# A change to a kernel

A Trainium2 kernel in Tile for eight cores. Each change is traced through the code before it is run; then its result is given, and at the end why.

## The inputs

From the reference program:

~~~python
kernel_name = 'mk_adj_ffn_d1_adj_r2_a4f6fe'
~~~

The reference program's inputs, by name, type and shape, before any split over the cores:

~~~text
x: bfloat16 [32, 256, 128]
adj: bfloat16 [256, 256]
L0_gnn_W1: bfloat16 [256, 128]
L0_gnn_b1: bfloat16 [256]
L0_gnn_g1: bfloat16 [256]
L0_gnn_be1: bfloat16 [256]
L0_gnn_W2: bfloat16 [128, 256]
L0_gnn_b2: bfloat16 [128]
L0_gnn_g2: bfloat16 [128]
L0_gnn_be2: bfloat16 [128]
L0_ffn_Wg: bfloat16 [128, 8]
L0_ffn_bg: bfloat16 [8]
L0_ffn_W1: bfloat16 [8, 128, 256]
L0_ffn_b1: bfloat16 [8, 256]
L0_ffn_W2: bfloat16 [8, 256, 128]
L0_ffn_b2: bfloat16 [8, 128]
~~~

## The kernel

This version passes the check below.

~~~python
import concourse.bass as bass
import concourse.tile as tile
from concourse import library_config, mybir
from concourse.replica_groups import (
    PhysicalAddress,
    logical_to_physical_core_id,
    get_dma_mask_from_physical,
)
ACT = mybir.ActivationFunctionType
ALU = mybir.AluOpType
AX = mybir.AxisListType
F32 = mybir.dt.float32
BF16 = mybir.dt.bfloat16
PE = mybir.EngineType.PE
ACTE = mybir.EngineType.Activation
DVE = mybir.EngineType.DVE
POOL = mybir.EngineType.Pool
SP = mybir.EngineType.SP
EPS = 1e-5
E, D, H, P = 8, 128, 256, 128
def input_shard_spec():
    return {"x": (("core_a", "core_b", "hbm"), None, None)}
def kernel(tc: tile.TileContext, ins: dict, outs: list) -> None:
    nc = tc.nc
    out = outs[0]
    x = ins["x"]
    groups = [list(range(8))]
    GT = ((0, 1), (2, 3), (4, 5), (6, 7))
    SENDERS = (((1, 8),), ((1, 8),), ((1, 8),), ((1, 4), (4, 8)))
    with (
        tc.sbuf_pool(name="const", bufs=1) as cp,
        tc.sbuf_pool(name="work", bufs=1) as wp,
        tc.sbuf_pool(name="hbuf", bufs=5) as hp,
        tc.psum_pool(name="pacc", bufs=1) as pa,
    ):
        a_sb = cp.tile([P, 2, 256], BF16, name="a_sb")
        nc.scalar.dma_start(out=a_sb[:], in_=ins["adj"].rearrange("(p c) m -> p c m", c=2))
        x_sb = cp.tile([P, 8, D], BF16, name="x_sb")
        xh = [x_sb[:, 4 * h:4 * h + 4] for h in range(2)]
        for hf in range(2):
            nc.sync.dma_start(
                out=xh[hf].rearrange("p (b c) d -> p b c d", c=2),
                in_=x[2 * hf:2 * hf + 2].rearrange("b (p c) d -> p b c d", c=2),
            )
        gw1 = cp.tile([P, 2, D], BF16, name="gw1")
        nc.sync.dma_start(out=gw1[:], in_=ins["L0_gnn_W1"].rearrange("(k h) d -> h k d", k=2))
        gw2 = cp.tile([P, H], BF16, name="gw2")
        nc.sync.dma_start(out=gw2[:], in_=ins["L0_gnn_W2"][:, :])
        grow = cp.tile([6, P], BF16, name="grow")
        nc.sync.dma_start(out=grow[0:2], in_=ins["L0_gnn_g1"].rearrange("(k h) -> k h", k=2))
        nc.sync.dma_start(out=grow[2:4], in_=ins["L0_gnn_be1"].rearrange("(k h) -> k h", k=2))
        nc.sync.dma_start(out=grow[4:5], in_=ins["L0_gnn_g2"].rearrange("(o d) -> o d", o=1))
        nc.sync.dma_start(out=grow[5:6], in_=ins["L0_gnn_be2"].rearrange("(o d) -> o d", o=1))
        w1v = ins["L0_ffn_W1"].rearrange("e d h -> d e h")
        wg = cp.tile([P, E], BF16, name="wg")
        nc.sync.dma_start(out=wg[:], in_=ins["L0_ffn_Wg"][:, :])
        fw1 = cp.tile([P, E * H], BF16, name="fw1")
        nc.sync.dma_start(out=fw1[:].rearrange("d (e h) -> d e h", e=E), in_=w1v)
        fr0 = cp.tile([P, E * H], BF16, name="fr0")
        nc.sync.dma_start(out=fr0[:].rearrange("d (e h) -> d e h", e=E), in_=w1v[0:1].to_broadcast([P, E, H]))
        bgb = cp.tile([P, E], BF16, name="bgb")
        nc.sync.dma_start(out=bgb[:], in_=ins["L0_ffn_bg"].rearrange("(o e) -> o e", o=1).to_broadcast([P, E]))
        fw2 = cp.tile([P, E, 2, D], BF16, name="fw2")
        nc.sync.dma_start(out=fw2[:], in_=ins["L0_ffn_W2"].rearrange("e (k h) d -> h e k d", k=2))
        fb2 = cp.tile([P, D], BF16, name="fb2")
        nc.gpsimd.memset(fb2[:], 0.0)
        for r in range(2):
            nc.sync.dma_start(out=fb2[r:P:32], in_=ins["L0_ffn_b2"][4 * r:4 * r + 4])
        o_sb = [wp.tile([P, len(g) * D], BF16, name=f"o_sb{i}") for i, g in enumerate(GT)]
        gout = [wp.tile([P, 8, len(g) * D], BF16, name=f"gout{i}") for i, g in enumerate(GT)]
        with tc.manual_schedule(engines={PE, ACTE, DVE, POOL}):
            _body(tc, nc, ins, cp, wp, hp, pa, groups, GT, o_sb, a_sb, x_sb, xh, gw1, gw2, grow, wg, bgb, fw1, fr0, fw2, fb2)
        ov = out.rearrange("(r b) (p c) d -> p r b (c d)", r=8, c=2)
        with tc.collective(replica_groups=groups, shared_outs=[g[:] for g in gout], sems=len(GT) + 1) as cc:
            for arm in tc.SwitchCoreId([POOL, SP]):
                rank = arm.logical % 8
                if rank == 0:
                    phys = [logical_to_physical_core_id(arm.logical + r, arm.node_id_4) for r in range(8)]
                    num = [bin(get_dma_mask_from_physical(p, arm.pa.phys)).count("1") for p in phys]
                    cc.wait_entry_barrier(synchronizes=[g[:] for g in gout])
                    for g in range(len(GT)):
                        nc.sync.dma_start(out=ov[:, 0, g], in_=o_sb[g][:])
                        for h, (lo, hi) in enumerate(SENDERS[g]):
                            cc.wait_inc(cc.sems[g + h], sum(num[lo:hi]), acquire=[gout[g][:, lo:hi]])
                            nc.sync.dma_start(out=ov[:, lo:hi, g], in_=gout[g][:, lo:hi])
                else:
                    tgt = logical_to_physical_core_id(arm.logical - rank, arm.node_id_4)
                    pa0 = PhysicalAddress.from_phys(tgt, node_id=arm.node_id_4)
                    mask = get_dma_mask_from_physical(arm.pa.phys, tgt)
                    for g in range(len(GT)):
                        cc.remote_dma(
                            gout[g][:, rank], o_sb[g][:], remote_sem=cc.sems[g + (g == 3 and rank >= 4)],
                            pid=pa0.pnc, routing_id=pa0.rid, dma_engine_mask=mask,
                        )
def _body(tc, nc, ins, cp, wp, hp, pa, groups, GT, o_sb, a_sb, x_sb, xh, gw1, gw2, grow, wg, bgb, fw1, fr0, fw2, fb2):
    ones = cp.tile([P, P], F32, name="ones")
    nc.vector.memset(ones[:], 1.0)
    ones_bf = cp.tile([P, P], BF16, name="ones_bf")
    nc.vector.memset(ones_bf[:], 1.0)
    eps_t = cp.tile([P, 1], F32, name="eps_t")
    nc.vector.memset(eps_t[:], EPS)
    junk1 = cp.tile([P, 1], F32, name="junk1")
    nc.scalar.activation(junk1[:], eps_t[:], ACT.Abs_reciprocal_sqrt)
    ident_f = cp.tile([P, P], F32, name="ident_f")
    nc.gpsimd.affine_select(out=ident_f[:], in_=ones[:], pattern=[[-1, P]], compare_op=ALU.is_equal, fill=0.0, base=0, channel_multiplier=1)
    ident = cp.tile([P, P], BF16, name="ident")
    nc.gpsimd.affine_select(out=ident[:], in_=ones_bf[:], pattern=[[-1, P]], compare_op=ALU.is_equal, fill=0.0, base=0, channel_multiplier=1)
    mhalf = cp.tile([P, 4], F32, name="mhalf")
    nc.vector.memset(mhalf[:], -0.5)
    st_c = wp.tile([P, 8], F32, name="st_c")
    sg = wp.tile([P, 8], F32, name="sg")
    u_c = wp.tile([P, 4], F32, name="u_c")
    rsum = wp.tile([P, 2, 4], F32, name="rsum")
    for z in (st_c, sg, u_c, rsum):
        nc.vector.memset(z[:], 0.0)
    def rowsel(K, name):
        t = cp.tile([8 * K, K], F32, name=name)
        nc.vector.tensor_reduce(out=t[:], in_=ident_f[0:8 * K, 0:8 * K].rearrange("p (r j) -> p j r", j=K), axis=AX.X, op=ALU.add)
        return t
    s8 = rowsel(8, "s8")
    sel1 = cp.tile([64, 4], F32, name="sel1")
    s4 = rowsel(4, "s4")
    sel2 = cp.tile([32, 2], F32, name="sel2")
    s2 = wp.tile([64, 2], F32, name="s2")
    nc.vector.tensor_reduce(out=s2[:, 0:1], in_=s8[:, 0:4], axis=AX.X, op=ALU.add)
    nc.vector.tensor_reduce(out=s2[:, 1:2], in_=s8[:, 4:6], axis=AX.X, op=ALU.add)
    nc.vector.tensor_scalar_mul(sel1[:, 1:4:2], s8[:, 6:8], 0.125)
    nc.vector.tensor_scalar_mul(s4[:, 0:2], s4[:, 0:2], 1.0 / 16)
    nc.vector.tensor_scalar_mul(sel1[:, 0:4:2], s2[:], 1.0 / 8192)
    nc.vector.scalar_tensor_tensor(out=sel2[:], in0=s4[:, 2:4], scalar=1.0 / 8192, in1=s4[:, 0:2], op0=ALU.mult, op1=ALU.add)
    xn2 = [wp.tile([P, len(g), D], BF16, name=f"xn2_{i}") for i, g in enumerate(GT)]
    for t in xn2:
        nc.gpsimd.memset(t[:, :, 0:1], 1.0)
    msk = [wp.tile([P, len(g), P], BF16, name=f"mask{i}") for i, g in enumerate(GT)]
    st1 = wp.tile([8, P], F32, name="st1")
    gat1 = wp.tile([64, P], F32, name="gat1")
    st2 = wp.tile([4, P], F32, name="st2")
    gat2 = wp.tile([32, P], F32, name="gat2")
    bank0 = pa.tile([P, 4, D], F32, name="bank0")
    bank1 = pa.tile([P, 2, D], F32, name="bank1")
    bankz = pa.tile([P, 2 * D + 8 * E], F32, name="bankz")
    zps = bankz[:, 2 * D:].rearrange("p (t e) -> p t e", t=8)
    where = {2: (bank0, 0), 3: (bank0, 1), 4: (bank0, 2), 5: (bank0, 3), 0: (bank1, 0), 1: (bank1, 1), 6: (bankz, 0), 7: (bankz, 1)}
    bank0f = bank0[:].rearrange("p t d -> p (t d)")
    bank1f = bank1[:].rearrange("p t d -> p (t d)")
    def toks(ts):
        b, i = where[ts[0]]
        f = b[:] if b is bankz else b[:].rearrange("p t d -> p (t d)")
        return f[:, i * D:(i + len(ts)) * D]
    def tok(t):
        return toks((t,))
    def warm(n, cols=512, dst=None):
        dst = bank0f if dst is None else dst
        for _ in range(n):
            nc.tensor.matmul(dst[:, 0:cols], lhsT=ones_bf[:], rhs=ones_bf[:].unsqueeze(1).to_broadcast([P, cols // P, P]), start=True, stop=True, skip_group_check=True)
    def resid(t, n, first):
        nc.tensor.matmul(toks(tuple(range(t, t + n))), lhsT=ident[:], rhs=x_sb[:, t:t + n], start=first, stop=False, skip_group_check=True)
    with tc.psum_pool(name="p1", bufs=1) as pp:
        def sm(shape, dt, name):
            return pp.tile(shape, dt, name=name, tag="s", bufs=1)
        def hb(shape, dt, name):
            return pp.tile(shape, dt, name=name, tag="h", bufs=4)
        mv = [wp.tile([P, 4, 2], F32, name=f"mv{h}") for h in range(2)]
        rstd = [wp.tile([P, 4], F32, name=f"rstd{h}") for h in range(2)]
        nm = [wp.tile([P, 4], F32, name=f"nm{h}") for h in range(2)]
        xs = [[wp.tile([P, D], BF16, name=f"xs{h}_{i}") for i in range(4)] for h in range(2)]
        lns = [wp.tile([P, 4, 6], F32, name=f"lns{h}") for h in range(2)]
        def bns(h, i):
            nc.vector.bn_stats(out=lns[h][:, i], in_=xh[h][:, i])
        def bna(h):
            for i in range(4):
                nc.vector.bn_aggr(out=mv[h][:, i], in_=lns[h][:, i])
        def ln1_rstd(h):
            nc.scalar.activation(rstd[h][:], mv[h][:, :, 1], ACT.Abs_reciprocal_sqrt, bias=eps_t[:, 0:1])
        def ln1_nm(h):
            nc.vector.scalar_tensor_tensor(out=nm[h][:], in0=mv[h][:, :, 0], scalar=-1.0, in1=rstd[h][:], op0=ALU.mult, op1=ALU.mult)
        def ln1_tile(h, i, eng):
            sc = rstd[h][:, i:i + 1]
            if eng == ACTE:
                nc.scalar.activation(xs[h][i][:], xh[h][:, i], ACT.Identity, bias=nm[h][:, i:i + 1], scale=sc)
            else:
                (nc.vector if eng == DVE else nc.gpsimd).tensor_scalar(out=xs[h][i][:], in0=xh[h][:, i], scalar1=mv[h][:, i, 0:1], scalar2=sc, op0=ALU.subtract, op1=ALU.mult)
        warm(7)
        a0 = wp.tile([P, 2, 256], BF16, name="a0")
        nc.gpsimd.affine_select(out=a0[:], in_=a_sb[:], pattern=[[1, 2], [-1, 256]], compare_op=ALU.not_equal, fill=0.0, base=0, channel_multiplier=2)
        cm = cp.tile([P, P], BF16, name="cm")
        nc.gpsimd.tensor_scalar(out=cm[:], in0=ident_f[:], scalar1=1.0 / P, scalar2=None, op0=ALU.subtract)
        gwt = wp.tile([P, 4, P], BF16, name="gwt")
        gwf = wp.tile([P, 4, P], F32, name="gwf")
        rs = wp.tile([P, 2], F32, name="rs")
        ajunk = wp.tile([P, 512], BF16, name="ajunk")
        ajunk2 = wp.tile([P, 256], BF16, name="ajunk2")
        for i in range(4):
            bns(0, i)
        nc.scalar.activation(ajunk[:, 0:256], a_sb[:, 0], ACT.Identity, accum_out=rs[:, 0:1])
        nc.scalar.activation(ajunk2[:], a_sb[:, 1], ACT.Identity, accum_out=rs[:, 1:2])
        bna(0)
        ln1_rstd(0)
        bns(1, 0)
        bns(1, 1)
        ps_cs = sm([P, 2], F32, "ps_cs")
        av = a0[:].rearrange("p c (q k) -> p c k q", k=2)
        for c in range(2):
            for c2 in range(2):
                nc.tensor.matmul(ps_cs[:, c:c + 1], lhsT=av[:, c2, c], rhs=ones_bf[:, 0:1], start=(c2 == 0), stop=(c2 == 1))
        deg = wp.tile([P, 2], F32, name="deg")
        nc.vector.tensor_add(deg[:], rs[:], ps_cs[:])
        dinv = wp.tile([P, 2], F32, name="dinv")
        nc.scalar.activation(dinv[:], deg[:], ACT.Abs_reciprocal_sqrt, bias=ones[:, 0:1])
        for m in msk:
            nc.gpsimd.memset(m[:], 0.0)
        ps_w = hb([P, 2, P], BF16, "ps_w")
        for k in range(2):
            nc.tensor.transpose(ps_w[:, k], gw1[:, k], ident[:])
        warm(2, 256)
        ln1_nm(0)
        ln1_tile(0, 0, DVE)
        dd = [wp.tile([P, P], BF16, name=f"dd{c}") for c in range(2)]
        for c in range(2):
            nc.vector.tensor_scalar(out=dd[c][:], in0=ident[:], scalar1=dinv[:, c:c + 1], scalar2=None, op0=ALU.mult)
        nc.scalar.copy(gwt[:, 0:2], ps_w[:])
        ln1_tile(0, 3, ACTE)
        for i in range(2, 4):
            bns(1, i)
        bna(1)
        ln1_tile(0, 1, DVE)
        ln1_tile(0, 2, DVE)
        nc.scalar.copy(gwf[:, 0], gwt[:, 0])
        aw = a_sb[:].rearrange("p c (q k) -> p c k q", k=2)
        ps_at = [hb([P, 2, P], F32, f"ps_at{c}") for c in range(2)]
        at = [wp.tile([P, 256], BF16, name=f"at{c}") for c in range(2)]
        for c in range(2):
            for c2 in range(2):
                nc.tensor.matmul(ps_at[c][:, c2], lhsT=aw[:, c2, c], rhs=dd[c2][:], start=True, stop=(c2 != c))
                if c2 == c:
                    nc.tensor.matmul(ps_at[c][:, c2], lhsT=ident[:], rhs=dd[c2][:], start=False, stop=True)
            nc.scalar.activation(at[c][:].rearrange("p (k q) -> p k q", k=2), ps_at[c][:], ACT.Identity, scale=dinv[:, c:c + 1])
            if c == 0:
                ln1_rstd(1)
        ln1_nm(1)
        ps_gw = sm([P, 14], F32, "ps_gw")
        nc.tensor.matmul(ps_gw[:, 0:6], lhsT=grow[:], rhs=ident[0:6, 0:6], start=True, stop=True)
        nc.tensor.matmul(ps_gw[:, 6:14], lhsT=cm[:], rhs=wg[:], start=True, stop=True)
        aggT = wp.tile([P, 4, 256], BF16, name="aggT")
        gb = wp.tile([P, 14], F32, name="gb")
        ps_agg = [hb([P, 256], F32, f"ps_agg{b}") for b in range(4)]
        ps_h = [[None, None], [None, None]]
        s12 = wp.tile([P, 2, 6], F32, name="s12")
        def agg(b):
            for c in range(2):
                nc.tensor.matmul(ps_agg[b][:], lhsT=xs[b // 2][2 * (b % 2) + c][:], rhs=at[c][:], start=(c == 0), stop=(c == 1))
        def agg_out(b):
            if b % 2 == 0:
                nc.scalar.activation(aggT[:, b], ps_agg[b][:], ACT.Identity, accum_out=sg[:, b:b + 1])
            else:
                nc.vector.tensor_scalar(out=aggT[:, b], in0=ps_agg[b][:], scalar1=1.0, scalar2=0.0, op0=ALU.mult, op1=ALU.add, accum_out=sg[:, b:b + 1])
        def h1(q):
            for k in (1, 0):
                ps_h[k][q] = hb([P, 512], F32, f"ps_h{k}{q}")
                nc.tensor.matmul(ps_h[k][q][:], lhsT=gwt[:, k], rhs=aggT[:, 2 * q:2 * q + 2].rearrange("p b n -> p (b n)"), start=True, stop=True)
        def h1_stat(q):
            nc.scalar.activation(ajunk[:], ps_h[0][q][:], ACT.Square, accum_out=st_c[:, 4 + q:5 + q])
            nc.vector.bn_stats(out=s12[:, q], in_=ps_h[1][q][:])
        agg(0)
        ln1_tile(1, 3, ACTE)
        agg_out(0)
        agg(1)
        ln1_tile(1, 0, DVE)
        ln1_tile(1, 1, DVE)
        ln1_tile(1, 2, DVE)
        agg_out(1)
        nc.vector.tensor_copy(gb[:], ps_gw[:])
        agg(2)
        agg(3)
        agg_out(2)
        agg_out(3)
        h1(0)
        h1_stat(0)
        h1(1)
        h1_stat(1)
        nc.vector.bn_aggr(out=st_c[:, 6:8], in_=s12[:].rearrange("p a s -> p (a s)"))
        nc.vector.scalar_tensor_tensor(out=st_c[:, 7:8], in0=st_c[:, 6:7], scalar=st_c[:, 6:7], in1=st_c[:, 7:8], op0=ALU.mult, op1=ALU.add)
        ps_s1 = sm([8, P], F32, "ps_s1")
        nc.tensor.matmul(ps_s1[:], lhsT=sg[:], rhs=gwf[:, 0], start=True, stop=False)
        warm(4, 256)
        nc.tensor.matmul(ps_s1[:], lhsT=st_c[:], rhs=ident_f[:], start=False, stop=True)
        nc.vector.tensor_copy(st1[:], ps_s1[:])
        with tc.collective(replica_groups=groups, shared_outs=[gat1[:]], sems=1) as cc:
            inc = cc.remote_dma_broadcast_einops(gat1[:], st1[:], remote_sem=cc.sems[0], repeat="R p f -> S (R p) f")
            cc.wait_inc(cc.sems[0], inc, acquire=[gat1[:]])
        fw1p = wp.tile([P, E * H], BF16, name="fw1p")
        wgc = wp.tile([P, 2 * E], BF16, name="wgc")
        nc.vector.tensor_copy(wgc[:, 0:E], gb[:, 6:14])
        ng = wp.tile([P, 5], F32, name="ng")
        nc.vector.tensor_scalar_mul(ng[:], gb[:, 0:5], -1.0)
        nc.vector.tensor_copy(ng[:, 1:2], gb[:, 1:2])
        nc.vector.tensor_tensor(out=wgc[:, E:], in0=gb[:, 6:14], in1=wgc[:, 0:E], op=ALU.subtract)
        nc.vector.tensor_tensor(out=fw1p[:, 0:1024], in0=fw1[:, 0:1024], in1=fr0[:, 0:1024], op=ALU.subtract)
        ps_wx = [bank1f.bitcast(BF16), bank0f.bitcast(BF16)]
        for k in range(2):
            nc.tensor.transpose(ps_wx[0][:, k * P:(k + 1) * P], gw2[:, k * P:(k + 1) * P], ident[:])
        nc.scalar.copy(gwt[:, 2:4].rearrange("p k d -> p (k d)"), ps_wx[0][:, 0:2 * P])
        nc.gpsimd.tensor_copy(gwf[:, 2:4], gwt[:, 2:4])
        xTr = wp.tile([P, 8, P], BF16, name="xTr")
        for t in range(8):
            nc.tensor.transpose(ps_wx[1][:, t * P:(t + 1) * P], x_sb[:, t], ident[:])
        nc.scalar.copy(xTr[:].rearrange("p t d -> p (t d)"), ps_wx[1])
        resid(6, 2, True)
        def zadd(t, lhsT):
            for j in range(2):
                nc.tensor.matmul(zps[:, t], lhsT=lhsT, rhs=wgc[:, j * E:(j + 1) * E], start=False, stop=False, skip_group_check=True)
        warm(2, 256, bank1f[:, 0:2 * D])
        def bn_head(ps, n, gam, name):
            v = wp.tile([P, n], F32, name=name + "v")
            if n == 1:
                nc.vector.tensor_scalar(out=v[:], in0=ps[:, 0:1], scalar1=ps[:, 0:1], scalar2=ps[:, 1:2], op0=ALU.mult, op1=ALU.subtract)
            else:
                nc.scalar.activation(v[:], ps[:, 0:n], ACT.Square)
                nc.vector.tensor_sub(v[:], v[:], ps[:, n:2 * n])
            r = wp.tile([P, n], F32, name=name + "r")
            nc.scalar.activation(r[:], v[:], ACT.Abs_reciprocal_sqrt, bias=eps_t[:, 0:1], scale=-1.0)
            gm = wp.tile([P, n], F32, name=name + "g")
            nc.vector.tensor_tensor(out=gm[:], in0=ps[:, 0:n], in1=gam, op=ALU.mult)
            return r, gm
        ps_g1 = sm([P, 4], F32, "ps_g1")
        nc.tensor.matmul(ps_g1[:], lhsT=gat1[:], rhs=sel1[:], start=True, stop=True)
        r1, gm1 = bn_head(ps_g1, 2, ng[:, 0:2], "b1")
        sc1 = wp.tile([P, 2], F32, name="sc1")
        t0 = wp.tile([P, 1], F32, name="t0")
        nt1 = wp.tile([P, 1], F32, name="nt1")
        nc.vector.tensor_mul(sc1[:], r1[:], gb[:, 0:2])
        nc.vector.scalar_tensor_tensor(out=t0[:], in0=r1[:, 0:1], scalar=gm1[:, 0:1], in1=gb[:, 2:3], op0=ALU.mult, op1=ALU.add)
        nc.vector.scalar_tensor_tensor(out=nt1[:], in0=r1[:, 1:2], scalar=gm1[:, 1:2], in1=gb[:, 3:4], op0=ALU.mult, op1=ALU.subtract)
        rl = [[wp.tile([P, 512], BF16, name=f"rl{k}{q}") for q in range(2)] for k in range(2)]
        nc.scalar.activation(rl[0][0][:], ps_h[0][0][:], ACT.Relu, bias=t0[:], scale=sc1[:, 0:1])
        nc.vector.tensor_scalar(out=rl[1][0][:], in0=ps_h[1][0][:], scalar1=sc1[:, 1:2], scalar2=nt1[:], op0=ALU.mult, op1=ALU.max)
        nc.scalar.activation(rl[0][1][:], ps_h[0][1][:], ACT.Relu, bias=t0[:], scale=sc1[:, 0:1], accum_out=rsum[:, 0, 2:3])
        nc.vector.scalar_tensor_tensor(out=rl[1][1][:], in0=ps_h[1][1][:], scalar=sc1[:, 1:2], in1=nt1[:].to_broadcast([P, 512]), op0=ALU.mult, op1=ALU.max, accum_out=rsum[:, 1, 2:3])
        for t in range(8):
            zadd(t, xTr[:, t])
        warm(5, 256, bank1f[:, 0:2 * D])
        ps_o = [hb([P, 512], F32, f"ps_o{q}") for q in range(2)]
        for q in range(2):
            for k in range(2):
                nc.tensor.matmul(ps_o[q][:], lhsT=gwt[:, 2 + k], rhs=rl[k][q][:], start=(k == 0), stop=(k == 1))
        so = wp.tile([P, 6], F32, name="so")
        nc.vector.bn_stats(out=so[:], in_=ps_o[0][:])
        nc.scalar.activation(ajunk[:], ps_o[1][:], ACT.Square, accum_out=u_c[:, 3:4])
        nc.vector.bn_aggr(out=u_c[:, 0:2], in_=so[:])
        nc.vector.scalar_tensor_tensor(out=u_c[:, 1:2], in0=u_c[:, 0:1], scalar=u_c[:, 0:1], in1=u_c[:, 1:2], op0=ALU.mult, op1=ALU.add)
        ps_s2 = sm([4, P], F32, "ps_s2")
        for k in range(2):
            nc.tensor.matmul(ps_s2[:], lhsT=rsum[:, k], rhs=gwf[:, 2 + k], start=(k == 0), stop=False)
        warm(1, 256, bank1f[:, 0:2 * D])
        nc.tensor.matmul(ps_s2[:], lhsT=u_c[:], rhs=ident_f[:], start=False, stop=True)
        nc.vector.tensor_copy(st2[:], ps_s2[:])
        with tc.collective(replica_groups=groups, shared_outs=[gat2[:]], sems=1) as cc:
            inc = cc.remote_dma_broadcast_einops(gat2[:], st2[:], remote_sem=cc.sems[0], repeat="R p f -> S (R p) f")
            cc.wait_inc(cc.sems[0], inc, acquire=[gat2[:]])
        nc.gpsimd.load_library(library_config._reserved_10)
        nc.vector.tensor_tensor(out=fw1p[:, 1024:], in0=fw1[:, 1024:], in1=fr0[:, 1024:], op=ALU.subtract)
        nc.sync.dma_start(out=fw1p[0:1, :], in_=ins["L0_ffn_b1"].rearrange("(o e) h -> o (e h)", o=1))
        resid(0, 2, True)
        resid(2, 4, True)
        wm = hb([P, 512], F32, "wm")
        warm(2, 256, wm[:])
        ps_g2 = sm([P, 2], F32, "ps_g2")
        nc.tensor.matmul(ps_g2[:], lhsT=gat2[:], rhs=sel2[:], start=True, stop=True)
        warm(6, 512, wm[:])
        r2, gm2 = bn_head(ps_g2, 1, ng[:, 4:5], "b2")
        sc2 = wp.tile([P, 1], F32, name="sc2")
        t2 = wp.tile([P, 1], F32, name="t2")
        nc.vector.scalar_tensor_tensor(out=t2[:], in0=r2[:], scalar=gm2[:], in1=gb[:, 5:6], op0=ALU.mult, op1=ALU.add)
        nc.vector.tensor_mul(sc2[:], r2[:], gb[:, 4:5])
        yT = [wp.tile([P, 256], BF16, name=f"yT{i}") for i in range(4)]
        def ymake(i):
            src = ps_o[i // 2][:, (i % 2) * 256:(i % 2) * 256 + 256]
            if i != 2:
                nc.scalar.activation(yT[i][:], src, ACT.Identity, bias=t2[:], scale=sc2[:])
            else:
                nc.vector.tensor_scalar(out=yT[i][:], in0=src, scalar1=sc2[:], scalar2=t2[:], op0=ALU.mult, op1=ALU.add)
        def yadd(i):
            for c in range(2):
                nc.tensor.matmul(tok(2 * i + c), lhsT=yT[i][:, c * P:(c + 1) * P], rhs=ident[:], start=False, stop=False, skip_group_check=True)
            for c in range(2):
                zadd(2 * i + c, yT[i][:, c * P:(c + 1) * P])
        mv2 = [wp.tile([P, len(g), 2], F32, name=f"mv2_{i}") for i, g in enumerate(GT)]
        rs2 = [wp.tile([P, len(g)], F32, name=f"rs2_{i}") for i, g in enumerate(GT)]
        ln2 = [wp.tile([P, len(g), 6], F32, name=f"ln2_{i}") for i, g in enumerate(GT)]
        def st_bn(g, lo, hi):
            for i in range(lo, hi):
                nc.vector.bn_stats(out=ln2[g][:, i], in_=tok(GT[g][i]))
        def st_ag(g):
            for i in range(len(GT[g])):
                nc.vector.bn_aggr(out=mv2[g][:, i], in_=ln2[g][:, i])
        ymake(0)
        ymake(2)
        yadd(0)
        yadd(2)
        ymake(1)
        ymake(3)
        yadd(1)
        st_bn(0, 0, 2)
        for i in range(2):
            nc.vector.bn_aggr(out=mv2[0][:, i], in_=ln2[0][:, i])
            nc.scalar.activation(rs2[0][:, i:i + 1], mv2[0][:, i, 1:2], ACT.Abs_reciprocal_sqrt, bias=eps_t[:, 0:1])
        nc.scalar.activation(junk1[:], eps_t[:], ACT.Gelu)
        yadd(3)
        warm(3, 512, wm[:])
    with tc.psum_pool(name="p2", bufs=1, reuse_waits="tile") as pp:
        def sm(shape, dt, name):
            return pp.tile(shape, dt, name=name, tag="t", bufs=1)
        xT = [wp.tile([P, len(g) * P], BF16, name=f"xT{i}") for i, g in enumerate(GT)]
        maskT = [wp.tile([P, len(g) * P], BF16, name=f"maskT{i}") for i, g in enumerate(GT)]
        mbc = [wp.tile([P, E, len(g) * P], BF16, name=f"mbc{i}") for i, g in enumerate(GT)]
        def ve_add(g):
            ve[g] = wp.tile([P, len(GT[g])], F32, name=f"ve{g}")
            nc.vector.tensor_scalar_add(ve[g][:], mv2[g][:, :, 1], EPS)
        def rs_pool(g):
            nc.gpsimd.tensor_tensor(out=rs2[g][:], in0=ve[g][:], in1=mhalf[:, 0:len(GT[g])], op=ALU.pow)
        top, sco, ve = {}, {}, {}
        def gate_score(g, part):
            n, t = len(GT[g]), GT[g][0]
            if part == 0:
                sco[g] = wp.tile([P, n, E], F32, name=f"sco{g}")
                if g == 0:
                    for i in range(n):
                        nc.vector.scalar_tensor_tensor(out=sco[g][:, i], in0=zps[:, t + i], scalar=rs2[g][:, i:i + 1], in1=bgb[:], op0=ALU.mult, op1=ALU.add)
                else:
                    nc.vector.tensor_tensor(out=sco[g][:], in0=zps[:, t:t + n], in1=rs2[g][:].unsqueeze(2).to_broadcast([P, n, E]), op=ALU.mult)
            else:
                nc.vector.tensor_tensor(out=sco[g][:], in0=sco[g][:], in1=bgb[:].unsqueeze(1).to_broadcast([P, n, E]), op=ALU.add)
        def gate_max(g):
            n = len(GT[g])
            top[g] = wp.tile([P, n, 8], F32, name=f"top{g}")
            for i in range(n):
                nc.vector.max(out=top[g][:, i], in_=sco[g][:, i])
        def gate_top(g):
            n = len(GT[g])
            nc.vector.tensor_tensor(
                out=msk[g][:].rearrange("p n (q s) -> p n q s", s=32)[:, :, :, 0:2], in0=sco[g][:].rearrange("p n (r q) -> p n q r", r=2),
                in1=top[g][:, :, 1:2].unsqueeze(3).to_broadcast([P, n, 4, 2]), op=ALU.is_ge)
        def gate_T(g):
            n = len(GT[g])
            ps_m = sm([P, n, P], BF16, f"ps_m{g}")
            for i in range(n):
                nc.tensor.transpose(ps_m[:, i], msk[g][:, i], ident[:])
            return ps_m
        def mask_bc(g, e):
            n, p = len(GT[g]) * P, 32 * (e % 4) + e // 4
            if e < NPOOL[g]:
                nc.gpsimd.partition_broadcast(mbc[g][:, e], maskT[g][p:p + 1, :], channels=P)
            else:
                nc.sync.dma_start(out=mbc[g][:, e], in_=maskT[g][p:p + 1, :].unsqueeze(1).to_broadcast([1, P, n]))
        def bias2(g):
            for i in range(len(GT[g])):
                nc.tensor.matmul(tok(GT[g][i]), lhsT=maskT[g][:, i * P:(i + 1) * P], rhs=fb2[:], start=False, stop=False, skip_group_check=True)
        steps = []
        for g, ts in enumerate(GT):
            w = 1 if len(ts) == 4 else 2
            steps += [(g, tuple(range(e, e + w))) for e in range(0, E, w)]
        PRE = (11, 12, 15)
        hgs, hms, pss, xcp = {}, {}, {}, []
        def up(s):
            g, es = steps[s]
            ps1 = pss[s]
            n = 512 // len(es)
            pv = ps1[:].rearrange("p a f -> p (a f)").rearrange("p (j k n) -> p j k n", k=2, n=n)
            for j, e in enumerate(es):
                for k in range(2):
                    nc.tensor.matmul(pv[:, j, k], lhsT=fw1p[:, e * H + k * P:e * H + (k + 1) * P], rhs=hms[s][:, j] if s in PRE else xT[g][:], start=True, stop=True)
        def mul(s):
            g, es = steps[s]
            n = 512 // len(es)
            if s in PRE:
                hms[s] = hp.tile([P, len(es), n], BF16, name="xm", tag="xm", bufs=len(PRE))
                nc.vector.tensor_tensor(
                    out=hms[s][:], in0=xT[g][:].unsqueeze(1).to_broadcast([P, len(es), n]), in1=mbc[g][:, es[0]:es[-1] + 1], op=ALU.mult)
                return
            hm = hp.tile([P, 1024], BF16, name="hm", tag="hm", bufs=16)
            m = mbc[g][:, es[0]:es[-1] + 1]
            nc.vector.tensor_tensor(
                out=hm[:].rearrange("p (j k n) -> p j k n", k=2, n=n), in0=hgs[s][:].rearrange("p (j k n) -> p j k n", k=2, n=n),
                in1=m.unsqueeze(2).to_broadcast([P, len(es), 2, n]), op=ALU.mult)
            hms[s] = hm[:].rearrange("p (j k n) -> p j k n", k=2, n=n)
        def down(s):
            g, es = steps[s]
            for i in range(len(GT[g])):
                for j, e in enumerate(es):
                    for k in range(2):
                        nc.tensor.matmul(tok(GT[g][i]), lhsT=hms[s][:, j, k, i * P:(i + 1) * P], rhs=fw2[:, e, k], start=False, stop=(e == E - 1 and k == 1), skip_group_check=True)
        def ln2_norm(g, i):
            nc.vector.tensor_scalar(out=xn2[g][:, i, 1:], in0=tok(GT[g][i])[:, 1:], scalar1=mv2[g][:, i, 0:1], scalar2=rs2[g][:, i:i + 1], op0=ALU.subtract, op1=ALU.mult)
        def ln2_T(g):
            n = len(GT[g])
            ps_x = sm([P, n, P], BF16, f"ps_x{g}")
            for i in range(n):
                nc.tensor.transpose(ps_x[:, i], xn2[g][:, i], ident[:])
            return ps_x
        vcopy, acopy = nc.vector.tensor_copy, nc.scalar.copy
        XC = (vcopy, vcopy, acopy, vcopy)
        MC = (vcopy, vcopy, vcopy, acopy)
        NPOOL = (4, 3, 4, 3)
        pend = {}
        def up_alloc(s):
            if s not in pss:
                pss[s] = pp.tile([P, 2, 512], F32, name=f"ps1_{s}", tag="b", bufs=2)
        def gelu(s):
            hg = hp.tile([P, 1024], BF16, name="hg", tag="hg", bufs=16)
            nc.scalar.activation(hg[:], pss[s][:].rearrange("p a f -> p (a f)"), ACT.Gelu)
            hgs[s] = hg
            if s in PRE:
                n = 512 // len(steps[s][1])
                hms[s] = hg[:].rearrange("p (j k n) -> p j k n", k=2, n=n)
        def evac(i):
            nc.scalar.copy(o_sb[i][:], toks(GT[i]))
        order = (
            "b10 n00 n01 b11 T0 sa0 xc0 ag1 mx0 up0 ve1 b20 pow1 tp0 b30 mT0 b21 ge0 up1 b31 ag2 mc0 ve2 n11 mk05 "
            "ge1 pow2 up2 sa1 n10 mk04 sb1 ag3 mk01 bias0 sa2 ge2 T1 mx1 mk07 up3 sb2 mk02 tp1 xc1 mx2 mk06 n20 "
            "mk00 mT1 ge3 up4 mc1 mk03 ve3 tp2 mk13 mu0 bias1 pow3 ge4 mT2 up5 mk15 mu1 mk11 dn0 mk16 ge5 mc2 n30 "
            "mk10 up6 mk17 mu2 mk12 dn1 mk27 ge6 mu3 mk22 dn2 mk14 mk21 sa3 n21 dn3 mk25 mu4 mk20 T2 up7 ev0 mk26 "
            "sb3 mu5 xc2 dn4 mk24 ge7 mx3 up8 tp3 dn5 mu7 ge8 mT3 up9 mu6 mc3 dn7 mu8 ge9 mk30 mk34 dn6 n31 mk23 "
            "mk33 up10 mu11 ev1 mk32 mk37 mu9 T3 up11 mk31 ge10 mk36 xc3 dn8 mu12 mk35 ge11 bias2 mu10 up12 dn9 "
            "ge12 up13 dn10 ge13 mu15 up14 dn11 mu13 ge14 up15 dn12 ev2 mu14 ge15 bias3 dn13 dn14 dn15 ev3 "
        )
        up_alloc(0)
        for tok_ in order.split():
            k = tok_.rstrip("0123456789")
            a = tok_[len(k):]
            if k in ("up", "ge", "mu", "dn"):
                s = int(a)
                if k == "up":
                    up_alloc(s)
                    up(s)
                elif k == "ge":
                    gelu(s)
                elif k == "mu":
                    mul(s)
                else:
                    down(s)
                continue
            g = int(a[0]) if a else 0
            if k == "b":
                st_bn(g, int(a[1]), int(a[1]) + 1)
            elif k == "ag":
                st_ag(g)
            elif k == "ve":
                ve_add(g)
            elif k == "pow":
                rs_pool(g)
            elif k == "n":
                ln2_norm(g, int(a[1]))
            elif k == "T":
                pend[k, g] = ln2_T(g)
            elif k == "xc":
                XC[g](xT[g][:].rearrange("p (i f) -> p i f", i=len(GT[g])), pend["T", g][:])
            elif k in ("sa", "sb"):
                gate_score(g, 0 if k == "sa" else 1)
            elif k == "mx":
                gate_max(g)
            elif k == "tp":
                gate_top(g)
            elif k == "mT":
                pend[k, g] = gate_T(g)
            elif k == "mc":
                MC[g](maskT[g][:].rearrange("p (i f) -> p i f", i=len(GT[g])), pend["mT", g][:])
            elif k == "bias":
                bias2(g)
            elif k == "mk":
                mask_bc(g, int(a[1]))
            elif k == "ev":
                evac(g)
~~~

## The check

Each version is built for the chip and then run in the instruction-level simulator with its race detector on. The run must end, and the outputs must be finite and agree with the reference within bounds. A version can fail by a data race, a semaphore race, a deadlock, NaN or inf, wrong values, a read of memory that it has not written, or a refusal by the build. The simulator fills memory that was never written with NaN and refuses most reads of bytes that still belong to an earlier tile. Tile gives a tile its slot at its first write; tiles of one tag take their slots in the order in which the code first writes them, while other ready work may be reordered; a deadlock over slots is found when the kernel is built.

## Change 1, to the kernel above

~~~diff
--- before.py
+++ after.py
@@ -373,16 +373,16 @@
         nc.vector.scalar_tensor_tensor(out=t2[:], in0=r2[:], scalar=gm2[:], in1=gb[:, 5:6], op0=ALU.mult, op1=ALU.add)
         nc.vector.tensor_mul(sc2[:], r2[:], gb[:, 4:5])
         yT = [wp.tile([P, 256], BF16, name=f"yT{i}") for i in range(4)]
-        def ymake(i):
-            src = ps_o[i // 2][:, (i % 2) * 256:(i % 2) * 256 + 256]
-            if i != 2:
-                nc.scalar.activation(yT[i][:], src, ACT.Identity, bias=t2[:], scale=sc2[:])
+        def ymake(i, lo, hi, eng):
+            o, c = yT[i][:, lo:hi], (i % 2) * 256
+            if eng == ACTE:
+                nc.scalar.activation(o, ps_o[i // 2][:, c + lo:c + hi], ACT.Identity, bias=t2[:], scale=sc2[:])
             else:
-                nc.vector.tensor_scalar(out=yT[i][:], in0=src, scalar1=sc2[:], scalar2=t2[:], op0=ALU.mult, op1=ALU.add)
-        def yadd(i):
-            for c in range(2):
+                nc.vector.tensor_scalar(out=o, in0=ps_o[i // 2][:, c + lo:c + hi], scalar1=sc2[:], scalar2=t2[:], op0=ALU.mult, op1=ALU.add)
+        def yadd(i, cs=(0, 1)):
+            for c in cs:
                 nc.tensor.matmul(tok(2 * i + c), lhsT=yT[i][:, c * P:(c + 1) * P], rhs=ident[:], start=False, stop=False, skip_group_check=True)
-            for c in range(2):
+            for c in cs:
                 zadd(2 * i + c, yT[i][:, c * P:(c + 1) * P])
         mv2 = [wp.tile([P, len(g), 2], F32, name=f"mv2_{i}") for i, g in enumerate(GT)]
         rs2 = [wp.tile([P, len(g)], F32, name=f"rs2_{i}") for i, g in enumerate(GT)]
@@ -393,19 +393,24 @@
         def st_ag(g):
             for i in range(len(GT[g])):
                 nc.vector.bn_aggr(out=mv2[g][:, i], in_=ln2[g][:, i])
-        ymake(0)
-        ymake(2)
-        yadd(0)
-        yadd(2)
-        ymake(1)
-        ymake(3)
-        yadd(1)
-        st_bn(0, 0, 2)
-        for i in range(2):
+        def stat0(i):
             nc.vector.bn_aggr(out=mv2[0][:, i], in_=ln2[0][:, i])
             nc.scalar.activation(rs2[0][:, i:i + 1], mv2[0][:, i, 1:2], ACT.Abs_reciprocal_sqrt, bias=eps_t[:, 0:1])
+        ymake(0, 0, P, ACTE)
+        ymake(2, 0, 2 * P, DVE)
+        yadd(0, (0,))
+        ymake(0, P, 2 * P, ACTE)
+        yadd(2)
+        ymake(3, 0, P, DVE)
+        yadd(0, (1,))
+        ymake(1, 0, 2 * P, ACTE)
+        yadd(3, (0,))
+        st_bn(0, 0, 1)
+        stat0(0)
+        yadd(1)
+        st_bn(0, 1, 2)
+        stat0(1)
         nc.scalar.activation(junk1[:], eps_t[:], ACT.Gelu)
-        yadd(3)
         warm(3, 512, wm[:])
     with tc.psum_pool(name="p2", bufs=1, reuse_waits="tile") as pp:
         def sm(shape, dt, name):
@@ -455,52 +460,49 @@
         def bias2(g):
             for i in range(len(GT[g])):
                 nc.tensor.matmul(tok(GT[g][i]), lhsT=maskT[g][:, i * P:(i + 1) * P], rhs=fb2[:], start=False, stop=False, skip_group_check=True)
-        steps = []
-        for g, ts in enumerate(GT):
-            w = 1 if len(ts) == 4 else 2
-            steps += [(g, tuple(range(e, e + w))) for e in range(0, E, w)]
-        PRE = (11, 12, 15)
+        steps = [(0, (i,), tuple(range(e, e + 4))) for i in range(2) for e in range(0, E, 4)]
+        steps += [(g, (0, 1), (e, e + 1)) for g in range(1, 4) for e in range(0, E, 2)]
+        PRE = (8, 13, 15)
         hgs, hms, pss, xcp = {}, {}, {}, []
         def up(s):
-            g, es = steps[s]
+            g, ts, es = steps[s]
             ps1 = pss[s]
             n = 512 // len(es)
             pv = ps1[:].rearrange("p a f -> p (a f)").rearrange("p (j k n) -> p j k n", k=2, n=n)
             for j, e in enumerate(es):
                 for k in range(2):
-                    nc.tensor.matmul(pv[:, j, k], lhsT=fw1p[:, e * H + k * P:e * H + (k + 1) * P], rhs=hms[s][:, j] if s in PRE else xT[g][:], start=True, stop=True)
+                    nc.tensor.matmul(pv[:, j, k], lhsT=fw1p[:, e * H + k * P:e * H + (k + 1) * P], rhs=hms[s][:, j] if s in PRE else xT[g][:, ts[0] * P:ts[0] * P + n], start=True, stop=True)
         def mul(s):
-            g, es = steps[s]
+            g, ts, es = steps[s]
             n = 512 // len(es)
             if s in PRE:
                 hms[s] = hp.tile([P, len(es), n], BF16, name="xm", tag="xm", bufs=len(PRE))
                 nc.vector.tensor_tensor(
-                    out=hms[s][:], in0=xT[g][:].unsqueeze(1).to_broadcast([P, len(es), n]), in1=mbc[g][:, es[0]:es[-1] + 1], op=ALU.mult)
+                    out=hms[s][:], in0=xT[g][:, ts[0] * P:ts[0] * P + n].unsqueeze(1).to_broadcast([P, len(es), n]), in1=mbc[g][:, es[0]:es[-1] + 1, ts[0] * P:ts[0] * P + n], op=ALU.mult)
                 return
             hm = hp.tile([P, 1024], BF16, name="hm", tag="hm", bufs=16)
-            m = mbc[g][:, es[0]:es[-1] + 1]
+            m = mbc[g][:, es[0]:es[-1] + 1, ts[0] * P:ts[0] * P + n]
             nc.vector.tensor_tensor(
                 out=hm[:].rearrange("p (j k n) -> p j k n", k=2, n=n), in0=hgs[s][:].rearrange("p (j k n) -> p j k n", k=2, n=n),
                 in1=m.unsqueeze(2).to_broadcast([P, len(es), 2, n]), op=ALU.mult)
             hms[s] = hm[:].rearrange("p (j k n) -> p j k n", k=2, n=n)
         def down(s):
-            g, es = steps[s]
-            for i in range(len(GT[g])):
+            g, ts, es = steps[s]
+            for i, t in enumerate(ts):
                 for j, e in enumerate(es):
                     for k in range(2):
-                        nc.tensor.matmul(tok(GT[g][i]), lhsT=hms[s][:, j, k, i * P:(i + 1) * P], rhs=fw2[:, e, k], start=False, stop=(e == E - 1 and k == 1), skip_group_check=True)
+                        nc.tensor.matmul(tok(GT[g][t]), lhsT=hms[s][:, j, k, i * P:(i + 1) * P], rhs=fw2[:, e, k], start=False, stop=(e == E - 1 and k == 1), skip_group_check=True)
         def ln2_norm(g, i):
             nc.vector.tensor_scalar(out=xn2[g][:, i, 1:], in0=tok(GT[g][i])[:, 1:], scalar1=mv2[g][:, i, 0:1], scalar2=rs2[g][:, i:i + 1], op0=ALU.subtract, op1=ALU.mult)
-        def ln2_T(g):
-            n = len(GT[g])
-            ps_x = sm([P, n, P], BF16, f"ps_x{g}")
-            for i in range(n):
-                nc.tensor.transpose(ps_x[:, i], xn2[g][:, i], ident[:])
+        def ln2_T(g, tiles=(0, 1)):
+            ps_x = sm([P, len(tiles), P], BF16, f"ps_x{g}_{tiles[0]}")
+            for i in tiles:
+                nc.tensor.transpose(ps_x[:, i - tiles[0]], xn2[g][:, i], ident[:])
             return ps_x
         vcopy, acopy = nc.vector.tensor_copy, nc.scalar.copy
-        XC = (vcopy, vcopy, acopy, vcopy)
-        MC = (vcopy, vcopy, vcopy, acopy)
-        NPOOL = (4, 3, 4, 3)
+        XC = (vcopy, vcopy, vcopy, acopy)
+        MC = (vcopy, vcopy, vcopy, vcopy)
+        NPOOL = (4, 3, 4, 4)
         pend = {}
         def up_alloc(s):
             if s not in pss:
@@ -510,18 +512,19 @@
             nc.scalar.activation(hg[:], pss[s][:].rearrange("p a f -> p (a f)"), ACT.Gelu)
             hgs[s] = hg
             if s in PRE:
-                n = 512 // len(steps[s][1])
+                n = 512 // len(steps[s][2])
                 hms[s] = hg[:].rearrange("p (j k n) -> p j k n", k=2, n=n)
         def evac(i):
             nc.scalar.copy(o_sb[i][:], toks(GT[i]))
         order = (
-            "b10 n00 n01 b11 T0 sa0 xc0 ag1 mx0 up0 ve1 b20 pow1 tp0 b30 mT0 b21 ge0 up1 b31 ag2 mc0 ve2 n11 mk05 "
-            "ge1 pow2 up2 sa1 n10 mk04 sb1 ag3 mk01 bias0 sa2 ge2 T1 mx1 mk07 up3 sb2 mk02 tp1 xc1 mx2 mk06 n20 "
-            "mk00 mT1 ge3 up4 mc1 mk03 ve3 tp2 mk13 mu0 bias1 pow3 ge4 mT2 up5 mk15 mu1 mk11 dn0 mk16 ge5 mc2 n30 "
-            "mk10 up6 mk17 mu2 mk12 dn1 mk27 ge6 mu3 mk22 dn2 mk14 mk21 sa3 n21 dn3 mk25 mu4 mk20 T2 up7 ev0 mk26 "
-            "sb3 mu5 xc2 dn4 mk24 ge7 mx3 up8 tp3 dn5 mu7 ge8 mT3 up9 mu6 mc3 dn7 mu8 ge9 mk30 mk34 dn6 n31 mk23 "
-            "mk33 up10 mu11 ev1 mk32 mk37 mu9 T3 up11 mk31 ge10 mk36 xc3 dn8 mu12 mk35 ge11 bias2 mu10 up12 dn9 "
-            "ge12 up13 dn10 ge13 mu15 up14 dn11 mu13 ge14 up15 dn12 ev2 mu14 ge15 bias3 dn13 dn14 dn15 ev3 "
+            "n00 b10 Tt0 n01 xt0 b11 up0 Y3 ag1 b21 y3 Tt1 ve1 ge0 up1 b20 pow1 sa0 ag2 mx0 xt1 ge1 tp0 ve2 n11 "
+            "mT0 pow2 up2 n10 mc0 sa1 mk02 mk05 ge2 T1 sb1 sa2 up3 mx1 xc1 mk01 mk06 tp1 sb2 bias0 mx2 ge3 mT1 "
+            "mk00 up4 mk07 tp2 mc1 n20 mk03 mk04 mT2 n21 ge4 bias1 mk10 up5 mc2 mk15 mu0 mk21 T2 bias2 mk24 ge5 "
+            "b31 up6 mk20 b30 mk26 xc2 dn0 mk11 mu2 ge6 mk16 mk12 up7 ag3 mu8 mk13 dn2 ve3 mu1 ge7 pow3 mk27 up8 "
+            "mu3 mk17 dn1 ge8 sa3 sb3 mk14 dn3 mx3 n30 up10 mk25 tp3 ev0 mu4 up9 mu5 mT3 dn4 ge9 mc3 n31 dn5 mk36 "
+            "mk32 mu7 ge10 mk33 T3 mk37 up11 mu6 mk22 mk34 dn7 xc3 mk23 ge11 mk35 mu13 dn6 mk30 mu10 up12 ev1 "
+            "mk31 mu9 up13 ge12 mu11 dn8 dn10 ge13 mu12 up14 mu15 dn11 ge14 dn9 up15 mu14 ev2 dn13 ge15 dn12 dn14 "
+            "dn15 bias3 ev3 "
         )
         up_alloc(0)
         for tok_ in order.split():
@@ -542,6 +545,14 @@
             g = int(a[0]) if a else 0
             if k == "b":
                 st_bn(g, int(a[1]), int(a[1]) + 1)
+            elif k == "Y":
+                ymake(3, P, 2 * P, DVE)
+            elif k == "y":
+                yadd(3, (1,))
+            elif k == "Tt":
+                pend[k, g] = ln2_T(0, (g,))
+            elif k == "xt":
+                XC[0](xT[0][:, g * P:(g + 1) * P], pend["Tt", g][:, 0])
             elif k == "ag":
                 st_ag(g)
             elif k == "ve":
~~~

### Trace

1. Hunks in order.
   - `ymake(i, lo, hi, eng)` writes a column range of `yT[i]` from `ps_o`. `yadd(i, cs)` adds single tokens.
   - The p1 tail is reordered with `stat0(i)`. `ymake(3, P, 2P)` and `yadd(3, (1,))` leave it.
   - `steps` become triples. Steps 0-3 are one token by four experts, and 4-15 are two tokens by two experts. `PRE` becomes (8, 13, 15).
   - `up`, `mul` and `down` slice `xT`, `mbc` and `tok` by `ts`. `ln2_T` takes tiles. XC, MC and NPOOL are altered.
   - `order` is new, with tokens Y, y, Tt and xt. Y3 reads `ps_o[1]` (pool p1, tag "h") inside the p2 block.

2. `ymake` ranges. i=0 gets 0:128 and 128:256 on ScalarE. i=2 gets 0:256 on VectorE, i=1 gets 0:256 on ScalarE, and i=3 gets 0:128 in p1 and 128:256 at Y3. For i=3, c=256, so Y3 reads `ps_o[1][:, 384:512]`, in bounds. Each VectorE form has one PSUM input and a bf16 SBUF output, which is legal. Every `yT` half has a writer before its `yadd`: `yadd(0,(0,))` after the first piece, `yadd(0,(1,))` after the second, `yadd(3,(0,))` after 0:128, y3 after Y3.

3. Statistics for group 0. `st_bn(0,0,1)` reads tok(0) after `yadd(0,(0,))`. `st_bn(0,1,2)` reads tok(1) after `yadd(0,(1,))`. `stat0` fills both columns of `rs2[0]`. The adds use `start=False` after the `resid` starts, so no second `first_mm` clears bits in bank0, bank1 or bankz. Token 7 sits in bankz at columns 256:512 and its `zps` row lies above that. y3 adds both once, before b31, ag3 and sa3. All eight tokens get their y exactly once.

4. PSUM space. `pa` holds 3 banks. p1 has "s" 1 + "h" 4. p2 has "t" 1 + "b" 2x2 = 4. 3+5 = 8 banks, the same as before.

5. Y3 after p1 has closed. Does an earlier p2 write destroy `ps_o[1]`? The text order is `Tt0 n01 xt0 b11 up0 Y3`, so Tt0 and up0 come first. The tile's release depends on all its accessors, and those include Y3. `reuse_waits="tile"` makes p2 wait by tile. If `ps1_0` covers the bank of `ps_o[1]`, up0 on TensorE must wait for Y3 on VectorE. Before Y3 the VectorE queue holds n00, b10, n01, xt0 and b11. None needs up0, since xt0 needs only Tt0, ahead of up0 on TensorE. That wait has no cycle.

6. The other placement: if "t" took the bank of `ps_o[1]`, Tt0 would wait for Y3 while xt0, ahead of Y3, waits for Tt0, which is a cycle. Tag "h" is used by ps_w, at0, at1, agg0-3, four ps_h, o0, o1, wm. Under plain rotation the last three would have indices 11, 12 and 13, and `ps_o[1]` would be in h slot 0. With "t" in the first or the last of the five banks, h slot 0 is neither of them. The allocator's layout is not printed, so this placement remains a risk, as does a builder check on using a tile after its pool closes.

7. Tag "t", one slot. Writers and readers in order are Tt0/xt0, Tt1/xt1, mT0/mc0, T1/xc1, mT1/mc1, mT2/mc2, T2/xc2, mT3/mc3, T3/xc3. Each reader is listed before the next writer, so there is no slot cycle. Keys `("Tt", g)` match in xt. `ps_x[:, i - tiles[0]]` gives index 0 for tile 1. xt1 writes `xT[0][:, 128:256]`, and up2 comes after it.

8. Tag "b", two slots. up0 ge0 up1 ge1 up2 ... ge8, then up10 and up9 are both live, then ge9 ge10 up11, ge11 up12 up13 ge12 ge13 up14 ge14 up15. There are never three live tiles. Sixteen `hg` tiles at most meet 16 buffers, and three `xm` meet 3.

9. Shapes. Step 0 has n=128, and `pv` is 4x2x128 = 1024 columns in two banks. Each matmul is a complete group, so clearing a neighbour's bits leaves finished data intact. Step 2 has ts=(1,): rhs is `xT[0][:,128:256]`, mask `mbc[0][:,0:4,128:256]`, and `down` has i=0, t=1, which reads hidden columns 0:128 into tok(1). Step 8 has ts=(0,1): n=256, columns 0:256, as before. Step 15 has experts 6 and 7 of group 3, also whole.

10. Masks before `mu`.
    - mu0 and mu2 need mk00-03, listed first. mu1 and mu3 need mk04-07, listed too.
    - mu4 10/11, mu5 12/13, mu6 14/15, mu7 16/17 are all earlier.
    - mu8 needs 20/21 and xc2, both earlier. mu9 22/23, mu10 24/25, mu11 26/27 hold.
    - mu12 30/31, mu13 32/33 with xc3, mu14 34/35, mu15 36/37 hold.
    - `PRE`: mu8<up8, mu13<up13, mu15<up15. Each other `mu` follows its `ge`.

11. Residual hazards. n10/n11 precede bias1 and dn4. n20/n21 precede bias2. n30/n31 precede dn12. ag1 follows b10 and b11, ag2 follows b21 and b20, ag3 follows b31 and b30. The pow results precede the norms and sa1-sa3. b10 and b11 read tokens 2 and 3 after `yadd(1)`.

12. Evacuations. ev0 follows dn0, dn2, dn1, dn3 and bias0. ev1 follows dn4, dn5, dn7, dn6. ev2 follows dn8, dn10, dn11, dn9. ev3 is last, after bias3. No expert is missed or repeated: 0-3 and 4-7 for each token of group 0, four pairs for the others.

13. Engines. NPOOL[3]=4 adds e=3 at partition 96, the same source partition already used for groups 0 and 2. XC[3] on ScalarE and MC[3] on VectorE read PSUM and write SBUF, which both may do. GpSimd gets no PSUM operand.

14. Weighing. Order, shapes, masks and slots close. The riskiest new access is Y3's read of `ps_o[1]` after the p1 block. What holds it is the per-tile release over all accessors together with `reuse_waits="tile"`, and VectorE can reach Y3 without up0. If that fails, a refusal, stale bytes or a slot cycle would follow. The forecast is a pass, with that reservation.

Verdict before the run: it passes the check (chance of passing: 60 in 100).

### Result

The version deadlocked.

~~~text
concourse.bass_interp.DeadlockException: Deadlock detected!
Core 0, ins I-517, BassTilePoolBoundary (release boundary of pool p1) from kernel.py::158 deadlocked waiting for instruction I-549, InstTensorScalarPtr from kernel.py::381 to complete in instruction I-517
Core 0, ins I-517, BassTilePoolBoundary (release boundary of pool p1) from kernel.py::158 deadlocked waiting for instruction I-3833, BassTileRelease from test.py::541 to start in instruction I-517
Core 0, ins I-518, BassTilePoolBoundary (alloc boundary of pool p2) from kernel.py::415 deadlocked waiting for instruction I-517, BassTilePoolBoundary (release boundary of pool p1) from kernel.py::158 to start in instruction I-518
Core 0, ins I-537, InstMatmult from kernel.py::500 deadlocked waiting for instruction I-518, BassTilePoolBoundary (alloc boundary of pool p2) from kernel.py::415 to complete in instruction I-537
Core 0, ins I-539, InstTensorCopy from kernel.py::555 deadlocked waiting for instruction I-518, BassTilePoolBoundary (alloc boundary of pool p2) from kernel.py::415 to complete in instruction I-539
Core 0, ins I-539, InstTensorCopy from kernel.py::555 deadlocked waiting for instruction I-537, InstMatmult from kernel.py::500 to complete in instruction I-539
Core 0, ins I-540, InstBNStats from kernel.py::392 deadlocked waiting for instruction I-539, InstTensorCopy from kernel.py::555 to start in instruction I-540
Core 0, ins I-541, InstMatmult from kernel.py::474 deadlocked waiting for instruction I-518, BassTilePoolBoundary (alloc boundary of pool p2) from kernel.py::415 to complete in instruction I-541
Core 0, ins I-541, InstMatmult from kernel.py::474 deadlocked waiting for instruction I-539, InstTensor
~~~

## Trying a fix

Step 5 trusted a per-tile wait, but the message shows a pool-wide one. I-517, the release boundary of p1, waits for I-549, the tensor_scalar of `ymake` at line 381, which is Y3's read of `ps_o[1]`. I-518, the alloc boundary of p2, waits for I-517, and I-537, the transpose of Tt0, waits for I-518. I-539, the copy of xt0, waits for I-537. I-540, the `bn_stats` of b11, waits for I-539 to start, and Y3 follows on the same VectorE queue, which closes the cycle. No bank placement is needed for it; the message is cut in I-541. The order entry `Y3` set this off. The fix puts the last access to `ps_o` before p1 closes. Y3 is the only such late access: y3 touches `yT[3]`, `bankz` and `wgc`, all outside p1, so it can stay.

~~~diff
--- before.py
+++ after.py
@@ -411,4 +411,5 @@
         st_bn(0, 1, 2)
         stat0(1)
+        ymake(3, P, 2 * P, DVE)
         nc.scalar.activation(junk1[:], eps_t[:], ACT.Gelu)
         warm(3, 512, wm[:])
@@ -518,5 +519,5 @@
             nc.scalar.copy(o_sb[i][:], toks(GT[i]))
         order = (
-            "n00 b10 Tt0 n01 xt0 b11 up0 Y3 ag1 b21 y3 Tt1 ve1 ge0 up1 b20 pow1 sa0 ag2 mx0 xt1 ge1 tp0 ve2 n11 "
+            "n00 b10 Tt0 n01 xt0 b11 up0 ag1 b21 y3 Tt1 ve1 ge0 up1 b20 pow1 sa0 ag2 mx0 xt1 ge1 tp0 ve2 n11 "
             "mT0 pow2 up2 n10 mc0 sa1 mk02 mk05 ge2 T1 sb1 sa2 up3 mx1 xc1 mk01 mk06 tp1 sb2 bias0 mx2 ge3 mT1 "
             "mk00 up4 mk07 tp2 mc1 n20 mk03 mk04 mT2 n21 ge4 bias1 mk10 up5 mc2 mk15 mu0 mk21 T2 bias2 mk24 ge5 "
@@ -546,6 +547,4 @@
             if k == "b":
                 st_bn(g, int(a[1]), int(a[1]) + 1)
-            elif k == "Y":
-                ymake(3, P, 2 * P, DVE)
             elif k == "y":
                 yadd(3, (1,))
~~~

VectorE now reads `ps_o[1]` right after the group 0 statistics, with every input ready and nothing of p2 before it. The p1 boundary can then release, so p2 and Tt0 can proceed. The split pieces, the late y3 and the new step order all stay. No tile or bank is added. The remaining risk is a fault later in `order` that the deadlock hid; its slots, masks and evacuations recount cleanly, so a pass is likely. Chance of passing: 90 in 100.

The patched version passed the check.

The pass confirms that the cycle is gone and that no second fault showed in the simulator; the patched version was not run on a chip. The patch cures the fault. It gives up Y3's place behind b11 and up0, so the last `ymake` piece now precedes n00 on VectorE. The late y3 and the split steps stay. Placing Y3 ahead of `Tt0` in `order` was not tried. The hunks were run together; none was run alone.

## Why change 1 failed

The deciding rule comes from the message: the first write of p2 waits at a boundary for the accesses to p1's tiles, `reuse_waits="tile"` notwithstanding. `tc.manual_schedule` lists DVE, so VectorE keeps the written order and cannot take Y3 ahead of xt0. Before the change all four `ymake` calls stood inside p1, ahead of every p2 instruction.

On a chip. The build stops while the instructions are being ordered, so no program exists and nothing reaches a chip.

The trace in hindsight. Step 5 went wrong. It says "`reuse_waits="tile"` makes p2 wait by tile" and that the wait "has no cycle"; the message shows p2's alloc boundary waiting for p1's release boundary all the same, and that one waiting for Y3. Step 6 then described the loop itself (Tt0 waits for Y3, xt0 ahead of Y3 waits for Tt0) but tied it to "t" landing on the bank of `ps_o[1]`. The message needs no such placement.

The printed code shows Y3 to be the only p1 reader listed after p2's first tile, with xt0 ahead of it on the same ordered engine. Step 4's own count, 3 + 5 = 8 banks, shows that p2 has no bank outside those of p1. That pair deserved the verdict, not a reservation in step 14, which rests on the same per-tile wait as step 5 and, like it, leaves out the wait at the pool boundary. The patched version passed with the rest of `order` as it was, so the slot, mask and evacuation order of steps 7, 8, 10 and 12 held.

Step 3 also misplaces token 7: `where` gives `(bankz, 1)`, so it occupies columns 128:256, and `zps` starts at 256.

To carry over. When a change moves an access to a PSUM pool's tile past the first write of the next pool that reuses its banks, check whether that access waits, by its engine's fixed order or by its inputs, for anything that needs the new pool. Do not rely on per-tile release to break the loop.
